# A change to a kernel

A Trainium2 kernel in raw Bass. Each change is traced through the code before it is run; then its result is given, and at the end why.

## The inputs

From the reference program:

~~~python
kernel_name = 'mk_gnn_resnorm_d4_gnn_r64_f7ae83'
~~~

The reference program's inputs, by name, type and shape:

~~~text
x: float32 [100000, 128]
src: int32 [50000]
dst: int32 [50000]
edge_attr_3: float32 [50000, 3]
edge_weight: float32 [50000]
L0_gnn_W: float32 [128, 128]
L0_gnn_att: float32 [1, 4, 64]
L0_gnn_bias: float32 [128]
L1_gnn_Wq: float32 [128, 128]
L1_gnn_Wk: float32 [128, 128]
L1_gnn_Wv: float32 [128, 128]
L1_gnn_Wo: float32 [128, 128]
L2_gnn_W0: float32 [128, 128]
L2_gnn_b0: float32 [128]
L2_gnn_W1: float32 [128, 128]
L2_gnn_b1: float32 [128]
L3_gnn_W_up0: float32 [32, 32]
L3_gnn_W_up1: float32 [32, 32]
L3_gnn_mlp_w0: float32 [8, 64]
L3_gnn_mlp_b0: float32 [64]
L3_gnn_mlp_w1: float32 [64, 64]
L3_gnn_mlp_b1: float32 [64]
L3_gnn_mlp_w2: float32 [64, 128]
L3_gnn_mlp_b2: float32 [128]
L3_gnn_W_out0: float32 [64, 32]
L3_gnn_W_out1: float32 [64, 32]
~~~

## The kernel

This version passes the check below. Parts that the changes do not touch are left out, as marked.

~~~python
from contextlib import ExitStack
import concourse.bass as bass
from concourse import mybir
ALU = mybir.AluOpType
ACT = mybir.ActivationFunctionType
F32 = mybir.dt.float32
I32 = mybir.dt.int32
P = 128
N = 100000
E = 50000
D = 128
HEADS = 4
# ... lines 13 to 17 left out
G = 8
SUPER = P * G
NSUPER = -(-N // SUPER)
LAST = N - SUPER
BUFS = 4
ITEMS = NSUPER
EIGHTS = CHUNKS // 8
PER_BUF = [-(-(ITEMS - u) // BUFS) for u in range(BUFS)]
# ... lines 26 to 33 left out
assert CHUNKS == 4 * ITEMS and EP >= E and N < PAD_ID
# ... lines 35 to 72 left out
def pipeline(engine, *parts, first=0, last=None):
    latest = max(lag for _, lag in parts)
    last = ITEMS + latest if last is None else last
    start = max(1 + -(-latest // BUFS) + 1, -(-first // BUFS))
    end = min(last, ITEMS) // BUFS
    def slot(t, u):
        for f, lag in parts:
            v = u - lag
            if not isinstance(t, int) or 0 <= BUFS * t + v < ITEMS:
                f(t + v // BUFS, v % BUFS)
    for q in range(first, start * BUFS):
        slot(q // BUFS, q % BUFS)
    with engine.Fori(start, end) as t:
        for u in range(BUFS):
            slot(t, u)
    for q in range(end * BUFS, last):
        slot(q // BUFS, q % BUFS)
def is_item(t, u, item):
    return isinstance(t, int) and BUFS * t + u == item
def node_rows(table, t, u):
    base = LAST if is_item(t, u, ITEMS - 1) else t * (BUFS * SUPER) + u * SUPER
# ... lines 94 to 96 left out
def four(tile, t, u):
    return tile[:, bass.ds(4 * BUFS * t + 4 * u, 4)]
# ... lines 99 to 102 left out
def prepare(nc, A, T, K):
    with ExitStack() as ctx:
# ... lines 105 to 185 left out
        def _(act):
# ... lines 187 to 192 left out
            for tile, name in [(K["bias0"], "L0_gnn_bias"), (K["b0"], "L2_gnn_b0"), (K["b1"], "L2_gnn_b1"), (K["mb2"], "L3_gnn_mlp_b2")]:
                act.dma_start(tile[:], A[name].rearrange("(a d) -> a d", a=1).broadcast_to([P, D])).then_inc(w_loaded, 16)
# ... lines 195 to 313 left out
def sort_and_scores(nc, A, T, K):
    with ExitStack() as ctx:
# ... lines 316 to 320 left out
        tp = ps("tp", [P, G, P])
# ... lines 322 to 342 left out
        turned = sem("turned")
# ... lines 344 to 349 left out
        def _(pool):
            pool.iota(place[:], pattern=[[1, SORTF]], base=0, channel_multiplier=SORTF).then_inc(place_ready, 1)
            def gather(t, u):
                wait_item(pool, gathered, t, u, 4, 64)
                wait_item(pool, xd_stored, t, u, 4, 16)
                pool.tensor_copy(ring[u][:], four(K["dst_idx"], t, u)).then_inc(ring_ready[u], 1)
# ... lines 356 to 362 left out
        def _(dve):
# ... lines 364 to 392 left out
            def turn_blocks(now):
                turns.append(now)
                dve.sem_inc(records_ready, 1)
                dve.wait_ge(turned, len(turns))
# ... lines 397 to 417 left out
        def _(pe):
            def turn(t, u):
                pe.wait_ge(x_loaded[u], 16 * t + 16)
                wait_item(pe, x_copied, t, u, 1)
                for g in range(G):
                    tr = pe.transpose(tp[:, g, :], x[u][:, g, :], K["ident"][:])
                tr.then_inc(x_turned[u], 1)
            def score(t, u):
                pe.wait_ge(x_copied[u], t + 1)
                wait_item(pe, s_ready, t, u, 2)
                for g in range(G):
                    mm = pe.matmul(sps[u % 2][:, g, 0:8], xT[u % 2][:, g, :], K["wa"][:], start=True, stop=True)
                mm.then_inc(scored[u], 1)
            before, more, place_now = 44, 8, 0
            for n, now in enumerate(turns):
# ... lines 433 to 440 left out
                tr.then_inc(turned, 1)
            pipeline(pe, (turn, 0), (score, 1), first=place_now)
        @block.scalar
        def _(act):
            def copy(t, u):
                act.wait_ge(x_turned[u], t + 1)
                wait_item(act, scored, t, u, 2)
                act.copy(xT[u % 2][:], tp[:]).then_inc(x_copied[u], 1)
            def take(t, u):
                act.wait_ge(scored[u], t + 1)
                wait_item(act, s_stored, t, u, 4, 16)
                act.copy(s[u][:], sps[u % 2][:, :, 0:8]).then_inc(s_ready[u], 1)
            pipeline(act, (copy, 0), (take, 2))
        @block.sync
        def _(sp):
# ... lines 456 to 463 left out
            def store_s(t, u):
                sp.wait_ge(s_ready[u], t + 1)
                if is_item(t, u, ITEMS - 1):
                    wait_item(sp, s_stored, t, u, 1, 16)
                sp.dma_start(node_rows(T["scores"], t, u), s[u][:]).then_inc(s_stored[u], 16)
            def zero_agg(t, u):
                if is_item(t, u, ITEMS - 1):
# ... lines 471 to 509 left out
def find_segments(dve, link, turner, seg, ids):
# ... lines 511 to 520 left out
    for col, row in [(ids[:, 0:1], seg["r_first"]), (ids[:, F - 1:F], seg["r_end"]), (seg["fullcol"][:], seg["r_full"])]:
        turn_by_vector(dve, turner, lambda scr: dve.tensor_copy(scr[:, 0:H], col.broadcast_to([P, H])))
# ... lines 523 to 574 left out
def gat_softmax(nc, A, T, K):
    with ExitStack() as ctx:
# ... lines 577 to 598 left out
        x_loaded, x_used, o_zeroed, o_stored = sems("x_loaded"), sems("x_used"), sem("o_zeroed"), sems("o_stored")
        norm = norm_of(sb, sems, K["eps"], y * 2, [tile[:, :, 0:D] for tile in o] * 2, width=G, bufs=2)
# ... lines 601 to 609 left out
        def _(sp):
# ... lines 611 to 618 left out
            def store_o(t, u):
                sp.wait_ge(norm["normed"][u], t + 1)
                if is_item(t, u, ITEMS - 1):
                    wait_item(sp, o_stored, t, u, 1, 16)
                sp.dma_start(node_rows(T["x1"], t, u), o[u % 2][:]).then_inc(o_stored[u], 16)
            pipeline(sp, (load_x, 0), (store_w, 2), (store_o, 3))
            for u in range(BUFS):
                sp.wait_ge(w_stored[u], 16 * PER_BUF[u])
                sp.wait_ge(o_stored[u], 16 * PER_BUF[u])
        @block.vector
        def _(dve):
# ... lines 630 to 635 left out
            def fill_ring(t, u):
                wait_item(dve, gathered, t, u, 4, 128)
                dve.tensor_copy(ring[u][:, 0, :], four(src_idx, t, u))
                dve.tensor_copy(ring[u][:, 1, :], four(dst_idx, t, u)).then_inc(ring_ready[u], 1)
# ... lines 640 to 643 left out
            def add_bias(t, u):
                dve.wait_ge(wp_ready[u], t + 1)
                wait_item(dve, w_stored, t, u, 4, 16)
                dve.tensor_tensor(w[u][:], wp[:], K["mb2"][:].unsqueeze(1).broadcast_to([P, 4, D]), ALU.add).then_inc(w_ready[u], 1)
            def shift_x(t, u):
                dve.wait_ge(x_loaded[u], 16 * t + 16)
                wait_item(dve, norm["normed"], t, u, 2)
# ... lines 651 to 655 left out
            pipeline(dve, (fill_ring, 0), (shift_x, 1), (lambda t, u: norm_scale(norm, dve, t, u), 2), (add_bias, 2), (take_rows, 4))
# ... lines 657 to 677 left out
            def give_rows(t, u):
                wait_item(dve, scattered, t, u, 4, 64)
                dve.tensor_copy(row_o[u][:], four_each(al, t, u).rearrange("p h j -> p j h"))
                dve.tensor_copy(out_ring[u][:], four(edge_idx, t, u)).then_inc(out_ready[u], 1)
            pipeline(dve, (give_rows, 0))
        @block.scalar
        def _(act):
# ... lines 685 to 688 left out
            def second(t, u):
# ... lines 690 to 693 left out
            pipeline(act, (first, 0), (second, 1), (lambda t, u: norm_root(norm, act, t, u), 1),
                     (lambda t, u: norm_apply(norm, act, t, u, o_stored), 2))
            act.wait_ge(shifted, 1)
            nc.scalar.activation(al[:], al[:], ACT.Exp).then_inc(ex_ready, 1)
            nc.scalar.activation(mx[:], mx[:], ACT.Exp, scale=-1.0).then_inc(ex_ready, 1)
        @block.tensor
        def _(pe):
            def first(t, u):
                wait_item(pe, h1_done, t, u, 1)
                for j in range(4):
                    mm = pe.matmul(hp1[:, j, :], K["m0g"][:, (4 * u + j) % 8, :], radial_block(K, t, u), start=True, stop=True)
                mm.then_inc(h1_ready[u], 1)
            def second(t, u):
# ... lines 707 to 710 left out
            def third(t, u):
                pe.wait_ge(h2_done[u], t + 1)
                wait_item(pe, w_ready, t, u, 1)
                for j in range(4):
                    mm = pe.matmul(wp[:, j, :], h2[u % 2][:, j, :], K["m2"][:], start=True, stop=True)
                mm.then_inc(wp_ready[u], 1)
            pipeline(pe, (first, 0), (second, 1), (third, 2))
            turn_by_tensor(pe, turner, K["ident"])
        @block.gpsimd
        def _(pool):
# ... lines 721 to 729 left out
            def scatter(t, u):
# ... lines 731 to 736 left out
            pipeline(pool, (scatter, 0))
# ... lines 738 to 740 left out
def gat_sums(nc, A, T, K):
    with ExitStack() as ctx:
# ... lines 743 to 749 left out
        turned = [ps(f"turned{i}", [P, 4, P]) for i in range(2)]
# ... lines 751 to 772 left out
        def _(dve):
# ... lines 774 to 784 left out
            for h in each:
                dve.wait_ge(rows_turned, h + 1)
                dve.tensor_copy(K["totB"][:, h, :].rearrange("p (r b) -> p b r", b=4), turned[h % 2][:, :, 0:quarter]).then_inc(rows_taken, 1)
            dve.wait_ge(roots_ready, 1)
            dve.reciprocal(K["dinvB"][:], K["dsqrtB"][:])
        @block.scalar
        def _(act):
            act.wait_ge(rows_taken, HEADS + 1)
            act.activation(K["dsqrtB"][:], K["totB"][:, HEADS, :], ACT.Sqrt, bias=K["one"][:, 0:1]).then_inc(roots_ready, 1)
        @block.tensor
        def _(pe):
            turn_by_tensor(pe, turner, K["ident"])
            pe.wait_ge(rows_loaded, 16 * (HEADS + 1))
            for h in each:
                if h >= 2:
                    pe.wait_ge(rows_taken, h - 1)
                for b in range(4):
                    tr = pe.transpose(turned[h % 2][:, b, :], rows[:, h, b * P:(b + 1) * P], K["ident"][:])
                tr.then_inc(rows_turned, 1)
    end_stage(nc, owned)
def over_rows(vector):
    return vector[:].unsqueeze(1).broadcast_to([P, G, D])
def over_columns(scalars):
    return scalars.unsqueeze(2).broadcast_to([P, G, D])
def norm_of(sb, sems, eps, y, o, width=G, root_degree=None, bufs=BUFS):
    norm = {"y": y, "o": o, "eps": eps, "root_degree": root_degree, "width": width, "bufs": bufs}
    for name, shape in [("stats", [P, width, 6]), ("diff", [P, width]), ("mv", [P, width, 2]), ("sd", [P, width]),
                        ("rs", [P, width]), ("nb", [P, width])]:
        norm[name] = [sb(f"{name}{u}", shape) for u in range(BUFS)]
    for name in ("stats_ready", "root_ready", "scale_ready", "normed", "chain", "weighted"):
        norm[name] = sems(f"norm_{name}")
# ... lines 816 to 830 left out
def norm_root(norm, act, t, u):
    act.wait_ge(norm["stats_ready"][u], t + 1)
    act.activation(norm["sd"][u][:], norm["mv"][u][:, :, 1], ACT.Sqrt, bias=norm["eps"][:, 0:1], scale=1.0 / D).then_inc(norm["root_ready"][u], 1)
def norm_scale(norm, dve, t, u):
    dve.wait_ge(norm["root_ready"][u], t + 1)
    wait_item(dve, norm["normed"], t, u, 4)
    if norm["root_degree"] is not None:
        dve.tensor_tensor(norm["sd"][u][:], norm["sd"][u][:], norm["root_degree"](t, u), ALU.mult).then_inc(norm["weighted"][u], 1)
        dve.wait_ge(norm["weighted"][u], t + 1)
    dve.reciprocal(norm["rs"][u][:], norm["sd"][u][:]).then_inc(norm["chain"][u], 1)
    dve.wait_ge(norm["chain"][u], 4 * t + 4)
    dve.scalar_tensor_tensor(out=norm["nb"][u][:], in0=norm["mv"][u][:, :, 0], scalar=-0.5, in1=norm["rs"][u][:],
                             op0=ALU.mult, op1=ALU.mult).then_inc(norm["scale_ready"][u], 1)
def norm_apply(norm, act, t, u, stored, by=16):
    act.wait_ge(norm["scale_ready"][u], t + 1)
    wait_item(act, stored, t, u, norm["bufs"], by)
    for g in range(norm["width"]):
        ac = act.activation(norm["o"][u][:, g, :], norm["y"][u][:, g, :], ACT.Identity,
                            bias=norm["nb"][u][:, g:g + 1], scale=norm["rs"][u][:, g:g + 1])
    ac.then_inc(norm["normed"][u], 1)
def move_nodes(sp, load, table, tiles, ready, stored):
    def store(t, u):
        sp.wait_ge(ready[u], t + 1)
        if is_item(t, u, ITEMS - 1):
            wait_item(sp, stored, t, u, 1, 16)
        sp.dma_start(node_rows(table, t, u), tiles[u][:]).then_inc(stored[u], 16)
    pipeline(sp, (load, 0), (store, 5))
    for u in range(BUFS):
        sp.wait_ge(stored[u], 16 * PER_BUF[u])
def first_layer(nc, A, T, K):
    with ExitStack() as ctx:
# ... lines 862 to 867 left out
        tp = [ps(f"tp{v}", [P, 4, P]) for v in range(2)]
        hp = [ps(f"hp{v}", [P, 4, D]) for v in range(2)]
        loaded, turned, copied, multiplied = sems("loaded"), sems("turned"), sems("copied"), sems("multiplied")
        scaled, used, stored, scattered = sems("scaled"), sems("used"), sems("stored"), sems("scattered")
        ring_ready, o_zeroed = sems("ring_ready"), sem("o_zeroed")
        norm = norm_of(sb, sems, K["eps"], y, [tile[:, :, 0:D] for tile in o], width=4)
        block = ctx.enter_context(nc.Block())
        @block.sync
        def _(sp):
            def load(t, u):
                wait_item(sp, used, t, u, 4)
                wait_item(sp, turned, t, u, 4)
                sp.dma_start(x[u][:], edge_rows(T["xdst"], t, u)).then_inc(loaded[u], 16)
            def store(t, u):
                sp.wait_ge(norm["normed"][u], t + 1)
                sp.dma_start(edge_rows(T["x1dst"], t, u), o[u][:, :, 0:D]).then_inc(stored[u], 16)
            pipeline(sp, (load, 0), (store, 5))
# ... lines 885 to 887 left out
        def _(pe):
            def turn(t, u):
                pe.wait_ge(loaded[u], 16 * t + 16)
                wait_item(pe, copied, t, u, 2)
                for j in range(4):
                    tr = pe.transpose(tp[u % 2][:, j, :], x[u][:, j, :], K["ident"][:])
                tr.then_inc(turned[u], 1)
            def multiply(t, u):
                pe.wait_ge(copied[u], t + 1)
                wait_item(pe, used, t, u, 2)
                for j in range(4):
                    mm = pe.matmul(hp[u % 2][:, j, :], xT[u % 2][:, j, :], K["wh"][:], start=True, stop=True)
                mm.then_inc(multiplied[u], 1)
            pipeline(pe, (turn, 0), (multiply, 1))
        @block.scalar
        def _(act):
            def copy(t, u):
                act.wait_ge(turned[u], t + 1)
                wait_item(act, multiplied, t, u, 2)
                act.copy(xT[u % 2][:], tp[u % 2][:]).then_inc(copied[u], 1)
            def apply(t, u):
                wait_item(act, scattered, t, u, 4, 64)
                norm_apply(norm, act, t, u, stored)
            act.wait_ge(o_zeroed, BUFS)
            pipeline(act, (copy, 0), (lambda t, u: norm_root(norm, act, t, u), 2), (apply, 3))
        @block.vector
        def _(dve):
            def multiply(t, u):
                dve.wait_ge(multiplied[u], t + 1)
                wait_item(dve, norm["normed"], t, u, 4)
                dve.tensor_tensor(y[u][:].rearrange("p j (a c) -> p j a c", a=HEADS),
                                  hp[u % 2][:].rearrange("p j (a c) -> p j a c", a=HEADS),
                                  four_each(K["totB"], t, u)[:, 0:HEADS].rearrange("p a j -> p j a").unsqueeze(3).broadcast_to([P, 4, HEADS, HC]),
                                  ALU.mult)
                dve.tensor_tensor(x[u][:], x[u][:], K["bias0"][:].unsqueeze(1).broadcast_to([P, 4, D]), ALU.add).then_inc(scaled[u], 1)
            def add(t, u):
# ... lines 924 to 927 left out
                dve.tensor_copy(ring[u][:], four(K["scat_idx"], t, u)).then_inc(ring_ready[u], 1)
# ... lines 929 to 933 left out
            pipeline(dve, (multiply, 0), (lambda t, u: norm_scale(norm, dve, t, u), 1), (add, 0))
        @block.gpsimd
        def _(pool):
            def scatter(t, u):
                pool.wait_ge(ring_ready[u], t + 1)
                pool.wait_ge(norm["normed"][u], t + 1)
# ... lines 940 to 943 left out
            pipeline(pool, (scatter, 0))
# ... lines 945 to 947 left out
def final_layer(nc, A, T, K, out):
    with ExitStack() as ctx:
# ... lines 950 to 955 left out
        norm = norm_of(sb, sems, K["eps"], y, o)
        block = ctx.enter_context(nc.Block())
        @block.sync
        def _(sp):
            def load(t, u):
# ... lines 961 to 963 left out
            move_nodes(sp, load, out, o, norm["normed"], stored)
        @block.vector
        def _(dve):
            def add(t, u):
                dve.wait_ge(loaded[u], 32 * t + 32)
                wait_item(dve, norm["normed"], t, u, 4)
# ... lines 970 to 972 left out
            pipeline(dve, (add, 0), (lambda t, u: norm_scale(norm, dve, t, u), 1))
        @block.scalar
        def _(act):
            pipeline(act, (lambda t, u: norm_root(norm, act, t, u), 0), (lambda t, u: norm_apply(norm, act, t, u, stored), 1))
    end_stage(nc, owned)
def gcn_nodes(nc, T, K, name, z_table, weight, bias, out_table, x_table=None):
    normed = x_table is not None
    with ExitStack() as ctx:
# ... lines 981 to 985 left out
        x = [sb(f"x{u}", [P, G, D]) for u in range(BUFS)] if normed else None
        xs = [sb(f"xs{u}", [P, 4, D]) for u in range(BUFS)]
        ring = [sb(f"ring{u}", [P, 4], I32) for u in range(BUFS)]
        tp = [ps(f"tp{v}", [P, G, P]) for v in range(2)]
        hp = [ps(f"hp{v}", [P, G, D]) for v in range(2)]
        loaded, turned, copied = sems("loaded"), sems("turned"), sems("copied")
        multiplied, taken, ready, stored = sems("multiplied"), sems("taken"), sems("ready"), sems("stored")
        x_loaded, x_scaled, x_used = sems("x_loaded"), sems("x_scaled"), sems("x_used")
        ring_ready, gathered, xs_stored = sems("ring_ready"), sems("gathered"), sems("xs_stored")
        norm = norm_of(sb, sems, K["eps"], y, o) if normed else None
        done = norm["normed"] if normed else ready
        block = ctx.enter_context(nc.Block())
        @block.sync
        def _(sp):
            def load(t, u):
                wait_item(sp, turned, t, u, 4)
                sp.dma_start(z[u][:], node_rows(z_table, t, u)).then_inc(loaded[u], 16)
                if normed:
                    wait_item(sp, x_used, t, u, 4)
                    sp.dma_start(x[u][:], node_rows(x_table, t, u)).then_inc(x_loaded[u], 16)
            def store_xs(t, u):
                sp.wait_ge(gathered[u], 64 * t + 64)
                sp.dma_start(edge_rows(T["xsrc"], t, u), xs[u][:]).then_inc(xs_stored[u], 16)
            def store(t, u):
                sp.wait_ge(done[u], t + 1)
# ... lines 1011 to 1017 stand in the diff
        @block.tensor
        def _(pe):
            def turn(t, u):
                pe.wait_ge(loaded[u], 16 * t + 16)
                wait_item(pe, copied, t, u, 2)
                for g in range(G):
                    tr = pe.transpose(tp[u % 2][:, g, :], z[u][:, g, :], K["ident"][:])
                tr.then_inc(turned[u], 1)
            def multiply(t, u):
                pe.wait_ge(copied[u], t + 1)
                wait_item(pe, taken, t, u, 2)
                for g in range(G):
                    mm = pe.matmul(hp[u % 2][:, g, :], uT[u % 2][:, g, :], weight[:], start=True, stop=True)
                mm.then_inc(multiplied[u], 1)
            pipeline(pe, (turn, 0), (multiply, 1))
        @block.scalar
        def _(act):
            def copy(t, u):
                act.wait_ge(turned[u], t + 1)
                wait_item(act, multiplied, t, u, 2)
                act.copy(uT[u % 2][:], tp[u % 2][:]).then_inc(copied[u], 1)
            def activate(t, u):
                act.wait_ge(taken[u], t + 1)
                wait_item(act, stored, t, u, 4, 16)
                for g in range(G):
                    ac = act.activation(o[u][:, g, :], y[u][:, g, :], ACT.Relu,
                                        scale=K["dinv"][:, bass.ds(BUFS * t + u, 1), g])
                ac.then_inc(ready[u], 1)
            if normed:
                pipeline(act, (copy, 0), (lambda t, u: norm_root(norm, act, t, u), 2),
                         (lambda t, u: norm_apply(norm, act, t, u, stored), 3))
            else:
                pipeline(act, (copy, 0), (activate, 2))
        @block.vector
        def _(dve):
            def fill_ring(t, u):
                wait_item(dve, gathered, t, u, 4, 64)
                dve.tensor_copy(ring[u][:], four(K["src_idx"], t, u)).then_inc(ring_ready[u], 1)
            def take(t, u):
                dve.wait_ge(multiplied[u], t + 1)
                wait_item(dve, done, t, u, 4)
                for g in range(G):
                    st = dve.scalar_tensor_tensor(out=y[u][:, g, :], in0=hp[u % 2][:, g, :],
                                                  scalar=K["dinv"][:, bass.ds(BUFS * t + u, 1), g], in1=bias[:],
                                                  op0=ALU.mult, op1=ALU.add)
                st.then_inc(taken[u], 1)
            def add(t, u):
                dve.wait_ge(taken[u], t + 1)
                dve.wait_ge(x_scaled[u], t + 1)
                dve.scalar_tensor_tensor(out=y[u][:], in0=y[u][:], scalar=0.0, in1=x[u][:],
                                         op0=ALU.max, op1=ALU.add).then_inc(x_used[u], 1)
# ... lines 1069 to 1077 stand in the diff
                pool.wait_ge(ring_ready[u], t + 1)
                wait_item(pool, xs_stored, t, u, 4, 16)
                pool.nop(nofuse=True)
                for j in range(4):
                    pool.indirect_dma_start(xs[u][:, j, :], None, z_table,
                                            bass.IndirectOffsetOnAxis(ring[u][:, j:j + 1], 0)).then_inc(gathered[u], 16)
            def scale(t, u):
                pool.wait_ge(x_loaded[u], 16 * t + 16)
                pool.tensor_tensor(x[u][:], x[u][:], over_columns(node_scalars(K["dsqrt"], t, u)), ALU.mult).then_inc(x_scaled[u], 1)
            if normed:
                pipeline(pool, (scale, 0), (gather, 0))
            else:
                pipeline(pool, (gather, 0))
    end_stage(nc, owned)
def gcn_first_nodes(nc, A, T, K):
    gcn_nodes(nc, T, K, "g0", T["z2"], K["w0"], K["b0"], T["z1"])
def gcn_second_nodes(nc, A, T, K):
    gcn_nodes(nc, T, K, "g1", T["z1"], K["w1"], K["b1"], T["x3"], T["z2"])
def attention_scores(nc, A, T, K):
    with ExitStack() as ctx:
        sb, ps, sem, sems, owned = stage_makers(nc, ctx, "asc")
        xs = [sb(f"xs{u}", [P, 4, ROW1]) for u in range(BUFS)]
# ... lines 1100 to 1108 left out
        x_loaded, rooted, o_stored = sems("x_loaded"), sems("rooted"), sems("o_stored")
        norm = norm_of(sb, sems, K["quarter_eps"], [tile[:, :, 0:D] for tile in x], o,
                       root_degree=lambda t, u: node_scalars(K["dsqrt"], t, u))
        tp = [ps(f"tp{v}", [P, 4, P]) for v in range(2)]
        qp = [ps(f"qp{v}", [P, 4, D]) for v in range(2)]
        sT = ps("sT", [P, 4, P])
        loaded, ring_ready, gathered, turned, copied = sems("loaded"), sems("ring_ready"), sems("gathered"), sems("turned"), sems("copied")
# ... lines 1116 to 1119 left out
        def _(pool):
            def gather(t, u):
                pool.wait_ge(ring_ready[u], t + 1)
                wait_item(pool, dotted, t, u, 4)
                wait_item(pool, stored, t, u, 4, 16)
                pool.nop(nofuse=True)
                for j in range(4):
                    pool.indirect_dma_start(xs[u][:, j, :], None, T["x1"],
                                            bass.IndirectOffsetOnAxis(ring[u][:, j:j + 1], 0)).then_inc(gathered[u], 16)
            pipeline(pool, (gather, 0))
        @block.sync
        def _(sp):
            def store(t, u):
                sp.wait_ge(gathered[u], 64 * t + 64)
                sp.dma_start(edge_rows(T["xsrc"], t, u), xs[u][:, :, 0:D]).then_inc(stored[u], 16)
            def load(t, u):
                wait_item(sp, turned, t, u, 4)
                sp.dma_start(xd[u][:], edge_rows(T["x1dst"], t, u)).then_inc(loaded[u], 16)
            def load_nodes(t, u):
                wait_item(sp, norm["normed"], t, u, 4)
                sp.dma_start(x[u][:], node_rows(T["x1"], t, u)).then_inc(x_loaded[u], 16)
            def store_nodes(t, u):
                sp.wait_ge(norm["normed"][u], t + 1)
# ... lines 1143 to 1149 stand in the diff
            sp.dma_start(T["w"].rearrange("(r f) -> r f", f=4 * P), rows[0:CHUNKS // 4].rearrange("p b i -> p (b i)")).then_inc(rows_stored, 16)
            sp.wait_ge(rows_stored, 16)
            for u in range(BUFS):
                sp.wait_ge(stored[u], 16 * PER_BUF[u])
        @block.tensor
        def _(pe):
            def turn(t, u):
                pe.wait_ge(loaded[u], 16 * t + 16)
                wait_item(pe, copied, t, u, 2)
                for j in range(4):
                    tr = pe.transpose(tp[u % 2][:, j, :], xd[u][:, j, :], K["ident"][:])
                tr.then_inc(turned[u], 1)
            def multiply(t, u):
                pe.wait_ge(copied[u], t + 1)
                wait_item(pe, dotted, t, u, 2)
                for j in range(4):
                    mm = pe.matmul(qp[u % 2][:, j, :], xdT[u % 2][:, j, :], K["wqk"][:], start=True, stop=True)
                mm.then_inc(multiplied[u], 1)
            pipeline(pe, (turn, 0), (multiply, 0))
            pe.wait_ge(all_scored, 1)
            for b in range(4):
                tr = pe.transpose(sT[0:CHUNKS // 4, b, :], scores[:].rearrange("p (r b) -> p b r", b=4)[:, b, :], K["ident"][:])
            tr.then_inc(scores_turned, 1)
        @block.scalar
        def _(act):
            def copy(t, u):
                act.wait_ge(turned[u], t + 1)
                wait_item(act, multiplied, t, u, 2)
                act.copy(xdT[u % 2][:], tp[u % 2][:]).then_inc(copied[u], 1)
            def root(t, u):
                act.wait_ge(x_loaded[u], 16 * t + 16)
# ... lines 1181 to 1187 stand in the diff
                wait_item(dve, gathered, t, u, 4, 64)
                dve.tensor_copy(ring[u][:], four(K["src_idx"], t, u)).then_inc(ring_ready[u], 1)
            def dot(t, u):
                dve.wait_ge(multiplied[u], t + 1)
                dve.wait_ge(gathered[u], 64 * t + 64)
                wait_item(dve, kept, t, u, 4)
                for j in range(4):
                    dt = dve.tensor_tensor_reduce(prod[u][:, j, :], qp[u % 2][:, j, :], xs[u][:, j, 0:D], 1.0, 0.0, ALU.mult, ALU.add,
                                                  four_scores[u][:, j:j + 1])
                dt.then_inc(dotted[u], 1)
                dve.wait_ge(dotted[u], t + 1)
                dve.tensor_copy(four(scores, t, u), four_scores[u][:]).then_inc(kept[u], 1)
            def measure(t, u):
                dve.wait_ge(x_loaded[u], 16 * t + 16)
                norm_measure(norm, dve, t, u)
# ... lines 1203 to 1209 stand in the diff
            for u in range(BUFS):
                dve.wait_ge(kept[u], PER_BUF[u])
            dve.sem_inc(all_scored, 1)
            dve.wait_ge(scores_turned, 1)
            dve.tensor_copy(rows[0:CHUNKS // 4], sT[0:CHUNKS // 4]).then_inc(rows_ready, 1)
    end_stage(nc, owned)
def attention_softmax(nc, A, T, K):
    with ExitStack() as ctx:
        sb, ps, sem, sems, owned = stage_makers(nc, ctx, "asm")
        e = sb("e", [P, CHUNKS])
        run = sb("run", [P, CHUNKS])
        top = sb("top", [P, CHUNKS])
        tot = sb("tot", [P, CHUNKS])
        rows = sb("rows", [P, 4, P])
        wp = ps("wp", [P, 4, P])
        turner = turner_of(sb, ps, sem)
        loaded, chain_v, shifted, ex_ready = sem("loaded"), sem("chain_v"), sem("shifted"), sem("ex_ready")
        w_ready, w_stored, rows_loaded, rows_turned = sem("w_ready"), sem("w_stored"), sem("rows_loaded"), sem("rows_turned")
        block = ctx.enter_context(nc.Block())
        quarter = CHUNKS // 4
# ... lines 1230 to 1264 left out
def edge_layer(nc, T, K, name, mode, self_table, out_dst, out_table):
    attn, normed = mode == "attention", mode != "first"
    weight, bias = (K["w0"], K["b0"]) if mode == "first" else (K["w1"], K["b1"])
    with ExitStack() as ctx:
        sb, ps, sem, sems, owned = stage_makers(nc, ctx, name)
        xs = [sb(f"xs{u}", [P, 4, D]) for u in range(BUFS)]
        own = [sb(f"own{u}", [P, 4, D]) for u in range(BUFS)]
        drow = [sb(f"drow{u}", [P, 4, P]) for u in range(BUFS)]
        same = [sb(f"same{u}", [P, 4, P]) for u in range(BUFS)]
# ... lines 1274 to 1278 left out
        x2 = [sb(f"x2{u}", [P, 4, D]) for u in range(BUFS)] if mode == "second" else None
        uT = [sb(f"uT{v}", [P, 4, P]) for v in range(2)]
        op = [ps(f"op{v}", [P, 4, P]) for v in range(2)]
        tp = [ps(f"tp{v}", [P, 4, P]) for v in range(2)]
        hp = [ps(f"hp{v}", [P, 4, D]) for v in range(2)]
        row_loaded, xs_loaded, own_loaded, x2_loaded = sems("row_loaded"), sems("xs_loaded"), sems("own_loaded"), sems("x2_loaded")
        masked, turned, u_copied, multiplied = sems("masked"), sems("turned"), sems("u_copied"), sems("multiplied")
        reduced, copied, combined, taken = sems("reduced"), sems("copied"), sems("combined"), sems("taken")
        x2_scaled, x2_used, ready, sring_ready = sems("x2_scaled"), sems("x2_used"), sems("ready"), sems("sring_ready")
        scattered, stored, zero_set = sems("scattered"), sems("stored"), sem("zero_set")
        norm = norm_of(sb, sems, K["eps"], y, o, width=4,
                       root_degree=(lambda t, u: four(K["dsqrtB"], t, u)) if attn else None) if normed else None
        done = norm["normed"] if normed else ready
        block = ctx.enter_context(nc.Block())
        @block.sync
        def _(sp):
            def load(t, u):
                wait_item(sp, masked, t, u, 4)
                sp.dma_start(drow[u][:], T["ids"][1:2, bass.ds(t * (4 * BUFS * P) + u * 4 * P, 4 * P)].broadcast_to([P, 4 * P])).then_inc(row_loaded[u], 16)
                wait_item(sp, reduced, t, u, 4, 4)
                sp.dma_start(xs[u][:], edge_rows(T["xsrc"], t, u)).then_inc(xs_loaded[u], 16)
                if attn:
                    wait_item(sp, combined, t, u, 4)
                else:
                    wait_item(sp, turned, t, u, 4)
                sp.dma_start(own[u][:], edge_rows(self_table, t, u)).then_inc(own_loaded[u], 16)
                if mode == "second":
                    wait_item(sp, x2_used, t, u, 4)
                    sp.dma_start(x2[u][:], edge_rows(T["z2dst"], t, u)).then_inc(x2_loaded[u], 16)
            def store(t, u):
                sp.wait_ge(done[u], t + 1)
                sp.dma_start(edge_rows(out_dst, t, u), o[u][:]).then_inc(stored[u], 16)
            pipeline(sp, (load, 0), (store, 6))
            for u in range(BUFS):
                sp.wait_ge(stored[u], 16 * PER_BUF[u])
        @block.gpsimd
        def _(pool):
            def scatter(t, u):
                pool.wait_ge(sring_ready[u], t + 1)
                pool.wait_ge(done[u], t + 1)
                pool.nop(nofuse=True)
# ... lines 1320 to 1338 stand in the diff
                    pe.wait_ge(masked[u], t + 1)
                    pe.wait_ge(xs_loaded[u], 16 * t + 16)
                for j in range(4):
                    sums = op[j % 2][:, 0, :]
                    if attn:
# ... lines 1344 to 1349 stand in the diff
                        wait_item(pe, copied, t, u, 1, 4)
                    before = out[u][:, j - 1, :] if j else out[(u - 1) % BUFS][:, 3, :]
                    pe.matmul(sums, carry[u][:, j, :], before, start=False, stop=True).then_inc(reduced[u], 1)
            def turn(t, u):
                pe.wait_ge(combined[u], t + 1)
                wait_item(pe, u_copied, t, u, 2)
                for j in range(4):
                    tr = pe.transpose(tp[u % 2][:, j, :], own[u][:, j, :], K["ident"][:])
                tr.then_inc(turned[u], 1)
            def multiply(t, u):
                pe.wait_ge(u_copied[u], t + 1)
                wait_item(pe, taken, t, u, 2)
                for j in range(4):
                    mm = pe.matmul(hp[u % 2][:, j, :], uT[u % 2][:, j, :], weight[:], start=True, stop=True)
# ... lines 1364 to 1370 stand in the diff
        def _(act):
            def copy_u(t, u):
                act.wait_ge(turned[u], t + 1)
                if attn:
                    wait_item(act, reduced, t, u, 2, 4)
                else:
                    wait_item(act, multiplied, t, u, 2)
                act.copy(uT[u % 2][:], tp[u % 2][:]).then_inc(u_copied[u], 1)
            def copy_out(t, u):
                wait_item(act, combined, t, u, 4)
                for j in range(4):
                    act.wait_ge(reduced[u], 4 * t + j + 1)
                    act.copy(out[u][:, j, :], op[j % 2][:, 0, :]).then_inc(copied[u], 1)
            def activate(t, u):
                act.wait_ge(taken[u], t + 1)
                wait_item(act, scattered, t, u, 4, 64)
                wait_item(act, stored, t, u, 4, 16)
                for j in range(4):
                    ac = act.activation(o[u][:, j, :], y[u][:, j, :], ACT.Relu, scale=K["dinvB"][:, bass.ds(4 * BUFS * t + 4 * u + j, 1)])
                ac.then_inc(ready[u], 1)
            def root(t, u):
                norm_root(norm, act, t, u)
            def apply(t, u):
# ... lines 1394 to 1400 stand in the diff
                pipeline(act, (copy_out, 0), (copy_u, 1), (activate, 4))
        @block.vector
        def _(dve):
            def masks(t, u):
                dve.wait_ge(row_loaded[u], 16 * t + 16)
                wait_item(dve, reduced, t, u, 4, 4)
                chunk = 4 * BUFS * t + 4 * u
                for j in range(4):
                    key = K["dstB"][:, bass.ds(chunk + j, 1)]
                    if attn:
                        dve.tensor_scalar(same[u][:, j, :], drow[u][:, j, :], key, K["wB"][:, bass.ds(chunk + j, 1)],
                                          ALU.is_equal, ALU.mult)
                    else:
                        dve.tensor_scalar(same[u][:, j, :], drow[u][:, j, :], key, None, ALU.is_equal)
                    mk = dve.tensor_scalar(carry[u][:, j, :], drow[u][:, j, :], K["carry_key"][:, bass.ds(chunk + j, 1)],
                                           None, ALU.is_equal)
                mk.then_inc(masked[u], 1)
            def fill_ring(t, u):
                wait_item(dve, scattered, t, u, 4, 64)
                dve.tensor_copy(sring[u][:], four(K["scat_idx"], t, u)).then_inc(sring_ready[u], 1)
            def combine(t, u):
                dve.wait_ge(copied[u], 4 * t + 4)
                dve.wait_ge(own_loaded[u], 16 * t + 16)
                if attn:
                    wait_item(dve, done, t, u, 4)
                    dve.scalar_tensor_tensor(out=y[u][:], in0=own[u][:], scalar=2.0, in1=out[u][:],
                                             op0=ALU.mult, op1=ALU.add).then_inc(combined[u], 1)
                    dve.wait_ge(combined[u], t + 1)
                    norm_measure(norm, dve, t, u)
                else:
                    dve.tensor_tensor(own[u][:], own[u][:], out[u][:], ALU.add).then_inc(combined[u], 1)
            def take(t, u):
                dve.wait_ge(multiplied[u], t + 1)
                wait_item(dve, done, t, u, 4)
                for j in range(4):
                    st = dve.scalar_tensor_tensor(out=y[u][:, j, :], in0=hp[u % 2][:, j, :],
# ... lines 1437 to 1445 stand in the diff
                dve.scalar_tensor_tensor(out=y[u][:], in0=y[u][:], scalar=0.0, in1=x2[u][:],
                                         op0=ALU.max, op1=ALU.add).then_inc(x2_used[u], 1)
                dve.wait_ge(x2_used[u], t + 1)
                norm_measure(norm, dve, t, u)
            def scale(t, u):
# ... lines 1451 to 1457 stand in the diff
                pipeline(dve, (masks, 0), (fill_ring, 4), (combine, 1), (take, 3))
    end_stage(nc, owned)
def second_layer(nc, A, T, K):
    edge_layer(nc, T, K, "ats", "attention", T["x1dst"], T["z2dst"], T["z2"])
def gcn_first_edges(nc, A, T, K):
    edge_layer(nc, T, K, "gs0", "first", T["z2dst"], T["z1dst"], T["z1"])
def gcn_second_edges(nc, A, T, K):
    edge_layer(nc, T, K, "gs1", "second", T["z1dst"], T["x3dst"], T["x3"])
def edge_sums(nc, T, K, name, mode, source):
    mace, attn = mode == "messages", mode == "attention"
    turning = mace or attn
    with ExitStack() as ctx:
        sb, ps, sem, sems, owned = stage_makers(nc, ctx, name)
        xs = [sb(f"xs{u}", [P, 4, D]) for u in range(BUFS)]
        drow = [sb(f"drow{u}", [P, 4, P]) for u in range(BUFS)]
        same = [sb(f"same{u}", [P, 4, P]) for u in range(BUFS)]
        carry = [sb(f"carry{u}", [P, 4, P]) for u in range(BUFS)]
        out = [sb(f"out{u}", [P, 4, D]) for u in range(BUFS)]
        gring = [sb(f"gring{u}", [P, 4], I32) for u in range(BUFS)]
        sring = [sb(f"sring{u}", [P, 4], I32) for u in range(BUFS)]
        op = [ps(f"op{v}", [P, 4, P]) for v in range(2)]
        parts = 2 if mace else 1
        if turning:
            sumT = [sb(f"sumT{v}", [P, parts, 4, P]) for v in range(2)]
            tp = [ps(f"tp{v}", [P, parts, 4, P]) for v in range(2 // parts)]
# ... lines 1483 to 1498 left out
        def _(sp):
            def load(t, u):
                wait_item(sp, masked, t, u, 4)
                sp.dma_start(drow[u][:], T["ids"][1:2, bass.ds(t * (4 * BUFS * P) + u * 4 * P, 4 * P)].broadcast_to([P, 4 * P])).then_inc(row_loaded[u], 16)
                if attn:
                    wait_item(sp, sums_turned, t, u, 4)
                    sp.dma_start(xs[u][:], edge_rows(T["xsrc"], t, u)).then_inc(gathered[u], 16)
# ... lines 1506 to 1508 left out
            pipeline(sp, (load, 0))
        @block.gpsimd
        def _(pool):
            def gather(t, u):
# ... lines 1513 to 1518 left out
                for j in range(4):
                    pool.indirect_dma_start(xs[u][:, j, :], None, source,
                                            bass.IndirectOffsetOnAxis(gring[u][:, j:j + 1], 0)).then_inc(gathered[u], 16)
            def scatter(t, u):
# ... lines 1523 to 1528 left out
            if attn:
                pipeline(pool, (scatter, 0))
            else:
                pipeline(pool, (gather, 0), (scatter, 3 if mace else 2))
# ... lines 1533 to 1535 left out
        def _(pe):
            def turn_x(t, u):
                pe.wait_ge(gathered[u], 64 * t + 64)
                wait_item(pe, x_copied, t, u, 1)
                for j in range(4):
                    tr = pe.transpose(xtp[:, j, :], xs[u][:, j, :], K["ident"][:])
                tr.then_inc(x_turned[u], 1)
            def project(t, u):
                pe.wait_ge(x_copied[u], t + 1)
                wait_item(pe, msg_ready, t, u, 2)
                for j in range(4):
                    mm = pe.matmul(up[u % 2][:, j, :], xsT[u % 2][:, j, :], K["wup"][:], start=True, stop=True)
                mm.then_inc(up_ready[u], 1)
            def turn_sums(t, u):
                pe.wait_ge(masked[u], t + 1)
                if mace:
                    pe.wait_ge(msg_ready[u], t + 1)
                else:
                    pe.wait_ge(gathered[u], 16 * t + 16)
                wait_item(pe, sums_copied, t, u, len(tp))
                for a in range(parts):
                    for j in range(4):
                        rows = msg[u][:, j, a * D:(a + 1) * D] if mace else xs[u][:, j, :]
                        mm = pe.matmul(tp[u % len(tp)][:, a, j, :], rows, same[u][:, j, :], start=True, stop=True)
                mm.then_inc(sums_turned[u], 1)
            def reduce(t, u):
                pe.wait_ge(masked[u], t + 1)
                if turning:
# ... lines 1564 to 1566 left out
                for j in range(4):
# ... lines 1568 to 1571 left out
                    elif attn:
                        pe.matmul(o, sumT[u % 2][:, 0, j, :], K["wvo"][:], start=True, stop=False)
                    else:
                        pe.matmul(o, same[u][:, j, :], xs[u][:, j, :], start=True, stop=False)
# ... lines 1576 to 1582 left out
            if mace:
                pipeline(pe, (reduce, 2), (turn_sums, 1), (turn_x, 0), (project, 0))
            elif attn:
                pipeline(pe, (turn_sums, 0), (reduce, 1))
            else:
                pipeline(pe, (reduce, 0))
        @block.scalar
        def _(act):
            def copy_x(t, u):
                act.wait_ge(x_turned[u], t + 1)
                wait_item(act, up_ready, t, u, 2)
                act.copy(xsT[u % 2][:], xtp[:]).then_inc(x_copied[u], 1)
            def copy_sums(t, u):
                act.wait_ge(sums_turned[u], t + 1)
                wait_item(act, reduced, t, u, 2, 4)
                act.copy(sumT[u % 2][:], tp[u % len(tp)][:]).then_inc(sums_copied[u], 1)
            def copy_out(t, u):
                wait_item(act, scattered, t, u, 4, 64)
                for j in range(4):
                    act.wait_ge(reduced[u], 4 * t + j + 1)
                    act.copy(out[u][:, j, :], op[j % 2][:, 0, :]).then_inc(copied[u], 1)
            if mace:
                pipeline(act, (copy_out, 2), (copy_sums, 1), (copy_x, 0))
            elif attn:
                pipeline(act, (copy_sums, 0), (copy_out, 1))
            else:
                pipeline(act, (copy_out, 0))
        @block.vector
        def _(dve):
            def fill_ring(t, u):
                wait_item(dve, gathered, t, u, 4, 64)
                dve.tensor_copy(gring[u][:], four(K["src_idx"], t, u)).then_inc(ring_ready[u], 1)
            def masks(t, u):
                wait_item(dve, scattered, t, u, 4, 64)
                dve.tensor_copy(sring[u][:], four(K["scat_idx"], t, u)).then_inc(sring_ready[u], 1)
# ... lines 1618 to 1620 left out
                for j in range(4):
                    key = K["dstB"][:, bass.ds(chunk + j, 1)]
                    if attn:
                        dve.tensor_scalar(same[u][:, j, :], drow[u][:, j, :], key, K["wB"][:, bass.ds(chunk + j, 1)],
                                          ALU.is_equal, ALU.mult)
                    else:
                        dve.tensor_scalar(same[u][:, j, :], drow[u][:, j, :], key, None, ALU.is_equal)
# ... lines 1628 to 1630 left out
            def messages(t, u):
# ... lines 1632 to 1638 left out
                axes = K["rhatB"][:, :, bass.ds(4 * BUFS * t + 4 * u, 4)].rearrange("p c j -> p j c").unsqueeze(3).broadcast_to([P, 4, 3, MUL])
                dve.tensor_tensor(m[:, :, 0], w[:, :, 0], v[:, :, 0], ALU.mult)
                link(dve.tensor_tensor(ws[u][:], w[:, :, 1], v[:, :, 0], ALU.mult))
                dve.tensor_tensor(m[:, :, 2:5], ws[u][:].unsqueeze(2).broadcast_to([P, 4, 3, MUL]), axes, ALU.mult)
                dve.tensor_tensor(m[:, :, 5:8], w[:, :, 2].unsqueeze(2).broadcast_to([P, 4, 3, MUL]), v[:, :, 1:4], ALU.mult)
# ... lines 1644 to 1648 left out
            if mace:
                pipeline(dve, (fill_ring, 0), (masks, 3), (messages, 4))
            elif attn:
                pipeline(dve, (masks, 0))
            else:
                pipeline(dve, (fill_ring, 0), (masks, 3))
# ... lines 1655 to 1657 left out
def radial_basis(nc, A, T, K):
    with ExitStack() as ctx:
# ... lines 1660 to 1672 left out
        def _(sp):
            for g in range(8):
                chunks = T["ew"].rearrange("a (t g i) -> a g t i", g=8, i=P)[:, g]
                sp.dma_start(r[NB * g:NB * (g + 1)], chunks.broadcast_to([NB, EIGHTS, P])).then_inc(loaded, 16)
# ... lines 1677 to 1695 left out
        def _(act):
            flat = r[0:rows].rearrange("p t i -> p (t i)")
            act.wait_ge(clipped, 1)
            act.activation(flat, flat, ACT.Square, bias=center[0:rows, 0:1], scale=float(NB - 1)).then_inc(squared, 1)
            act.wait_ge(squared, 1)
            act.activation(flat, flat, ACT.Exp, scale=-0.5).then_inc(expd, 1)
# ... lines 1702 to 1728 left out
def kept(sb):
    K = {}
# ... lines 1731 to 1746 left out
    K["dinvB"], K["dsqrtB"] = sb("dinvB", [P, CHUNKS]), sb("dsqrtB", [P, CHUNKS])
# ... lines 1748 to 1755 left out
        K = kept(stage_makers(nc, ctx, "kept")[0])
# ... lines 1757 to 1780 left out
~~~

## The check

Each version is built for the chip and then run in the instruction-level simulator with its race detector on. The run must end, and the outputs must be finite and agree with the reference within bounds. A version can fail by a data race, a semaphore race, a deadlock, NaN or inf, wrong values, a read of memory that it has not written, or a refusal by the build. The simulator fills memory that was never written with NaN and refuses most reads of bytes that still belong to an earlier tile.

## Change 1, to the kernel above

~~~diff
--- before.py
+++ after.py
@@ -1011,7 +1011,7 @@
                 if is_item(t, u, ITEMS - 1):
                     wait_item(sp, stored, t, u, 1, 16)
                 sp.dma_start(node_rows(out_table, t, u), o[u][:]).then_inc(stored[u], 16)
-            pipeline(sp, (load, 0), (store_xs, 2), (store, 5))
+            pipeline(sp, (load, 0), (store_xs, 3), (store, 5))
             for u in range(BUFS):
                 sp.wait_ge(xs_stored[u], 16 * PER_BUF[u])
                 sp.wait_ge(stored[u], 16 * PER_BUF[u])
@@ -1069,9 +1069,9 @@
                 dve.wait_ge(x_used[u], t + 1)
                 norm_measure(norm, dve, t, u)
             if normed:
-                pipeline(dve, (fill_ring, 0), (take, 0), (lambda t, u: norm_scale(norm, dve, t, u), 1), (add, 0))
+                pipeline(dve, (fill_ring, 0), (take, 2), (lambda t, u: norm_scale(norm, dve, t, u), 3), (add, 2))
             else:
-                pipeline(dve, (fill_ring, 0), (take, 0))
+                pipeline(dve, (fill_ring, 0), (take, 2))
         @block.gpsimd
         def _(pool):
             def gather(t, u):
@@ -1143,7 +1143,7 @@
                 if is_item(t, u, ITEMS - 1):
                     wait_item(sp, o_stored, t, u, 1, 16)
                 sp.dma_start(node_rows(T["z2"], t, u), o[u][:]).then_inc(o_stored[u], 16)
-            pipeline(sp, (load, 0), (load_nodes, 0), (store, 2), (store_nodes, 3))
+            pipeline(sp, (load, 0), (load_nodes, 0), (store, 3), (store_nodes, 4))
             for u in range(BUFS):
                 sp.wait_ge(o_stored[u], 16 * PER_BUF[u])
             sp.wait_ge(rows_ready, 1)
@@ -1181,7 +1181,7 @@
                 act.activation(K["dsqrt"][:, bass.ds(BUFS * t + u, 1), :], x[u][:, :, D:D + 1].rearrange("p g a -> p a g"),
                                ACT.Sqrt, bias=K["one"][:, 0:1]).then_inc(rooted[u], 1)
                 norm_root(norm, act, t, u)
-            pipeline(act, (copy, 0), (root, 0), (lambda t, u: norm_apply(norm, act, t, u, o_stored), 1))
+            pipeline(act, (copy, 0), (root, 1), (lambda t, u: norm_apply(norm, act, t, u, o_stored), 2))
         @block.vector
         def _(dve):
             def fill_ring(t, u):
@@ -1203,7 +1203,7 @@
             def scale(t, u):
                 dve.wait_ge(rooted[u], t + 1)
                 norm_scale(norm, dve, t, u)
-            pipeline(dve, (fill_ring, 0), (measure, 0), (scale, 1), (dot, 3))
+            pipeline(dve, (fill_ring, 0), (measure, 1), (scale, 2), (dot, 3))
             for u in range(BUFS):
                 dve.wait_ge(rooted[u], PER_BUF[u])
             dve.reciprocal(K["dinv"][:], K["dsqrt"][:])
@@ -1320,19 +1320,30 @@
                 for j in range(4):
                     pool.indirect_dma_start(out_table, bass.IndirectOffsetOnAxis(sring[u][:, j:j + 1], 0), o[u][:, j, :], None,
                                             bounds_check=N - 1, oob_is_err=False).then_inc(scattered[u], 16)
-            pipeline(pool, (scatter, 0))
+            def scale_x2(t, u):
+                pool.wait_ge(x2_loaded[u], 16 * t + 16)
+                pool.tensor_tensor(x2[u][:], x2[u][:], four(K["dsqrtB"], t, u).unsqueeze(2).broadcast_to([P, 4, D]), ALU.mult).then_inc(x2_scaled[u], 1)
+            if mode == "second":
+                pipeline(pool, (scale_x2, 0), (scatter, 5))
+            else:
+                pipeline(pool, (scatter, 0))
             for u in range(BUFS):
                 pool.wait_ge(scattered[u], 64 * PER_BUF[u])
         @block.tensor
         def _(pe):
-            def turn_sums(t, u):
+            def can_turn_sums(t, u):
                 pe.wait_ge(masked[u], t + 1)
                 pe.wait_ge(xs_loaded[u], 16 * t + 16)
                 wait_item(pe, u_copied, t, u, 2)
-                for j in range(4):
-                    mm = pe.matmul(tp[u % 2][:, j, :], xs[u][:, j, :], same[u][:, j, :], start=True, stop=True)
-                mm.then_inc(turned[u], 1)
+            def turn_sums(t, u, j):
+                mm = pe.matmul(tp[u % 2][:, j, :], xs[u][:, j, :], same[u][:, j, :], start=True, stop=True)
+                if j == 3:
+                    mm.then_inc(turned[u], 1)
             def reduce(t, u):
+                after = (t + (u + 1) // BUFS, (u + 1) % BUFS)
+                turning = attn and not is_item(t, u, ITEMS - 1)
+                if turning:
+                    can_turn_sums(*after)
                 if attn:
                     pe.wait_ge(u_copied[u], t + 1)
                 else:
@@ -1344,6 +1355,8 @@
                         pe.matmul(sums, uT[u % 2][:, j, :], K["wvo"][:], start=True, stop=False)
                     else:
                         pe.matmul(sums, same[u][:, j, :], xs[u][:, j, :], start=True, stop=False)
+                    if turning:
+                        turn_sums(*after, j)
                     if j:
                         pe.wait_ge(copied[u], 4 * t + j)
                     else:
@@ -1364,7 +1377,10 @@
                 mm.then_inc(multiplied[u], 1)
             pe.wait_ge(zero_set, 1)
             if attn:
-                pipeline(pe, (turn_sums, 0), (reduce, 1))
+                can_turn_sums(0, 0)
+                for j in range(4):
+                    turn_sums(0, 0, j)
+                pipeline(pe, (reduce, 0))
             else:
                 pipeline(pe, (reduce, 0), (turn, 1), (multiply, 2))
         @block.scalar
@@ -1394,7 +1410,7 @@
                 wait_item(act, scattered, t, u, 4, 64)
                 norm_apply(norm, act, t, u, stored)
             if attn:
-                pipeline(act, (root, 2), (copy_u, 0), (copy_out, 1), (apply, 3))
+                pipeline(act, (copy_u, 0), (copy_out, 1), (root, 3), (apply, 4))
             elif normed:
                 pipeline(act, (root, 4), (copy_out, 0), (copy_u, 1), (apply, 5))
             else:
@@ -1437,9 +1453,6 @@
                                                   scalar=K["dinvB"][:, bass.ds(4 * BUFS * t + 4 * u + j, 1)], in1=bias[:],
                                                   op0=ALU.mult, op1=ALU.add)
                 st.then_inc(taken[u], 1)
-                if normed:
-                    dve.wait_ge(x2_loaded[u], 16 * t + 16)
-                    dve.tensor_tensor(x2[u][:], x2[u][:], four(K["dsqrtB"], t, u).unsqueeze(2).broadcast_to([P, 4, D]), ALU.mult).then_inc(x2_scaled[u], 1)
             def add(t, u):
                 dve.wait_ge(x2_scaled[u], t + 1)
                 dve.wait_ge(taken[u], t + 1)
@@ -1451,7 +1464,7 @@
                 norm_scale(norm, dve, t, u)
             dve.memset(out[BUFS - 1][:, 3, :], 0.0).then_inc(zero_set, 1)
             if attn:
-                pipeline(dve, (masks, 0), (fill_ring, 3), (scale, 2), (combine, 1))
+                pipeline(dve, (masks, 0), (fill_ring, 4), (scale, 3), (combine, 2))
             elif normed:
                 pipeline(dve, (masks, 0), (fill_ring, 4), (combine, 1), (take, 3), (scale, 4), (add, 3))
             else:
~~~

### Trace

1. The diff, in order.
- `gcn_nodes` SP: `store_xs` lag 2 to 3 (xs, `gathered`, `xs_stored`).
- `gcn_nodes` DVE: `take` and `add` lag 0 to 2, `norm_scale` 1 to 3 (y, hp, `taken`, `x_used`).
- `attention_scores` SP: `store` 2 to 3, `store_nodes` 3 to 4.
- `attention_scores` ACT: `root` 0 to 1, `norm_apply` 1 to 2.
- `attention_scores` DVE: `measure` 0 to 1, `scale` 1 to 2.
- `edge_layer` Pool: new `scale_x2` on x2 and `x2_scaled` in mode "second", with `scatter` at lag 5 there.
- `edge_layer` PE, attention: `turn_sums` is split by j and interleaved into `reduce`, working on the next item; tp, `turned`, `u_copied`, `copied`, `reduced`.
- `edge_layer` PE start: item 0 is turned before the pipeline, then `(reduce, 0)` alone.
- `edge_layer` ACT, attention: order `(copy_u, 0), (copy_out, 1), (root, 3), (apply, 4)`.
- `edge_layer` DVE: the x2 multiply leaves `take`; attention lags become ring 4, scale 3, combine 2.

2. Pipeline arithmetic. ITEMS = ceil(100000/1024) = 98, BUFS = 4. With greatest lag 0, `start` = 2 and `end` = 98//4 = 24, so items 0..7 and 96..97 are unrolled and 8..95 are in the Fori. Within a slot q the parts run in the written order, a part of lag L handling item q-L.

3. Does `after` ever name item 98? `turning = attn and not is_item(t, u, ITEMS - 1)`; item 97 is t=24, u=1, unrolled with t an int, so it does not turn. Item 95 (t=23, u=3) gives `after` = (24, 0), item 96. In the loop `is_item` is false and the last loop item is 95. The bounds are right.

4. `attention_scores` runs before the "ats" stage by data dependence, so can its new lags block? In ACT slot i, `copy(i)` needs `turned(i)`. PE reaches that after `multiply(i-1)`, which waits for `dotted` of i-3. DVE does `dot(i-3)` in slot i, behind `scale(i-2)`, which needs `rooted(i-2)`, given by ACT in slot i-1. That chain goes strictly backwards. `measure(i-1)` in that DVE slot needs `x_loaded(i-1)`, and `load_nodes` there needs `normed(i-5)`, from ACT slot i-3. `norm_apply(i)` in ACT slot i+2 waits for the store of i-4, which SP makes in slot i after `normed(i-4)`. No cycle.

5. Is data in that stage still protected? x[u] is reloaded only after `normed` of four items before, and `norm_apply` follows `root` on ACT and waits `scale_ready`, which follows `measure` on DVE. `store` at lag 3 still waits `gathered`, and Pool's `gather` waits `stored` of i-4, which SP issues in slot i-1. This stage closes.

6. Now attention mode of `edge_layer`, first items. PE, before the pipeline: `can_turn_sums(0, 0)` waits `masked[0]` >= 1 and `xs_loaded[0]` >= 16, then four matmuls into tp[0], the last raising `turned[0]` to 1. ACT slot 0: `copy_u(0,0)` waits `turned[0]` >= 1, passes, copies tp[0] to uT[0], and `u_copied[0]` = 1. `copy_out` has lag 1, so item -1 is skipped by the `0 <=` guard in the unrolled part.

7. PE `reduce(0,0)`: `after` = (0, 1). `can_turn_sums(0, 1)` waits `masked[1]` >= 1 and `xs_loaded[1]` >= 16, both coming from DVE and SP slot 1. The `u_copied` distance of 2 asks nothing for item 1. Then `pe.wait_ge(u_copied[u], t + 1)` passes with 1.

8. Do masks(1) and the loads arrive? DVE `masks` at lag 0 waits `reduced` four items back, nothing yet, and `combine` at lag 2 is not due before slot 2. SP's load likewise has nothing earlier to wait for in slot 1. PE gets past.

9. The j loop of `reduce(0,0)`. j=0: the `wvo` matmul to op[0], then `turn_sums(0, 1, 0)`, no increment as j != 3. `wait_item(pe, copied, t, u, 1, 4)` has no item before item 0. The carry matmul raises `reduced[0]` to 1.

10. j=1: the `wvo` matmul to op[1], then `turn_sums(0, 1, 1)`, again no increment, then `pe.wait_ge(copied[u], 4 * t + j)`, that is `copied[0]` >= 1. Who raises `copied[0]`? The only line is in `copy_out`: `act.copy(out[u][:, j, :], op[j % 2][:, 0, :]).then_inc(copied[u], 1)`, for item 0.

11. Where does ACT issue `copy_out(0,0)`? In slot 1, after `copy_u(0,1)`, because `pipeline(act, (copy_u, 0), (copy_out, 1), ...)` takes `copy_u` first. `copy_u(0,1)` begins with `act.wait_ge(turned[u], t + 1)`: `turned[1]` >= 1.

12. Who raises `turned[1]`? In attention mode, only `if j == 3: mm.then_inc(turned[u], 1)` in `turn_sums`, called for item 1 by PE at j=3 of `reduce(0,0)`. PE is held at j=1, two trips earlier. The `turn` function, which also increments `turned`, is not in the attention pipeline.

13. Can either side slip past? PE's sequence needs `copied[0]` = 1 while it is 0; ACT's needs `turned[1]` = 1 while it is 0. Each engine has one instruction stream and a blocked wait holds what is behind it. In the former order PE issued all of `turn_sums(1)` ahead of `reduce(0)`, so `turned[1]` did not depend on any `copied`. The interleaving makes it depend on `copied[0]` >= 2 too, before j=3. The cycle is closed: PE waits for `copy_out(0)` j=0, ACT waits for the turn of item 1. It does not depend on timing. The omitted lines 1345 to 1348 lie inside `reduce`; the printed waits suffice for the cycle.

14. Remaining places, briefly. `scale_x2` is SBUF only, x2 in and out, legal for GpSimd; `x2_loaded` and `x2_scaled` guard it, and `add` waits `x2_scaled`. The scatter at lag 5 lets Pool scale first. `gcn_nodes` `take(i)` in slot i+2 waits `multiplied(i)`; PE `multiply(i)` needs `taken(i-2)`, from DVE slot i, so it goes backwards. `fill_ring(i)` needs `gathered(i-4)`, whose Pool `gather` needs `xs_stored` of i-8, from SP slot i-5, before the lag-5 store of that slot. No earlier failure shows there.

15. Weighing. The circular wait in the "ats" stage is met on every schedule at item 1, after stages whose waits trace clean. Nothing found earlier races. The forecast is a hang of PE, ACT and then the others.

Verdict before the run: it deadlocks (chance of passing: 3 in 100).

### Result

The version deadlocked.

~~~text
DeadlockException: Deadlock detected!
simulate(): machine quiescent with 38 timeline(s) still parked — deadlock:
  core 0 I-10973: parked on SemWait { wait: SyncWait { sync_type: semaphore, id: 132, ant_name: Some("ats_reduced0"), wait_mode: sem_ge_imm, wait_value: Some(4), wait_reg: None }, receive_overhead_ns: 0 }
  core 0 I-11211: parked on SemWait { wait: SyncWait { sync_type: semaphore, id: 160, ant_name: Some("ats_sring_ready0"), wait_mode: sem_ge_imm, wait_value: Some(1), wait_reg: None }, receive_overhead_ns: 8 }
  core 0 I-11450: parked on SemWait { wait: SyncWait { sync_type: semaphore, id: 136, ant_name: Some("ats_copied0"), wait_mode: sem_ge_imm, wait_value: Some(1), wait_reg: None }, receive_overhead_ns: 29 }
  core 0 I-11752: parked on SemWait { wait: SyncWait { sync_type: semaphore, id: 121, ant_name: Some("ats_turned1"), wait_mode: sem_ge_imm, wait_value: Some(1), wait_reg: None }, receive_overhead_ns: 8 }
[cut]
~~~

## Trying a fix

Steps 10 to 12 found it: PE parks on `ats_copied0` >= 1, ACT on `ats_turned1` >= 1. The `ats_reduced0` >= 4 and `ats_sring_ready0` >= 1 lines are followers; the message is cut. Taking `copy_out` before `copy_u` breaks the cycle and keeps the interleaving.

~~~diff
--- before.py
+++ after.py
@@ -1411,5 +1411,5 @@
                 norm_apply(norm, act, t, u, stored)
             if attn:
-                pipeline(act, (copy_u, 0), (copy_out, 1), (root, 3), (apply, 4))
+                pipeline(act, (copy_out, 1), (copy_u, 0), (root, 3), (apply, 4))
             elif normed:
                 pipeline(act, (root, 4), (copy_out, 0), (copy_u, 1), (apply, 5))
~~~

ACT now serves every `copied` of item i-1 before it waits for `turned` of item i, which PE raises at j=3 of `reduce(i-1)`. PE's needs on `u_copied` lie one slot back, and `root` and `apply` keep their lags. No wait, buffer or count changes. The remaining risk is a race or second deadlock in the later layers, or in left-out lines, that this hang hid. Chance of passing: 89 in 100.

The patched version passed the check.

The run confirms that `copy_out` first ends the cycle and that no later layer fails the check; the patched version was not run on a chip. The patch cures the fault and keeps the interleaving. It gives up one overlap: `copy_u` now also stands behind the j=2 and j=3 copies of the item before, which the cycle did not require, since `turned` needs only `copied` of j=0 and j=1. One exception to the forecast's j=3: `turned` of item 0 rises before the pipeline.

## Why change 1 failed

The rule that decides the case is that each engine runs one instruction stream in order, so a wait holds back whatever increment stands behind it. Earlier, the pipeline `(turn_sums, 0), (reduce, 1)` turned the next item in full before `reduce`, so `copy_u` first was safe. A chip would hang too: the Trainium skill's page on debugging hangs names unsatisfiable semaphore waits as a usual cause of kernel hangs.

The trace in hindsight. The forecast was right, by the real cause. Steps 10 to 12 decided it. Step 13 is false in "The omitted lines 1345 to 1348 lie inside `reduce`": no line of `reduce` is left out, since those lines stand in the diff. The cycle never rested on a gap. The result settles that the stages traced before "ats" did not stop the run first, and the patched version passes with their new lags.

To carry over. When one engine's work for the next item is interleaved between handshakes of the current item, check the partner engine's order within a slot: the copies of the current item that the first engine awaits before it raises the next item's increment must be issued before the partner's wait for that increment.
